# A change to a kernel

A Trainium2 kernel in raw Bass. Each change is traced through the code before it is run; then its result is given, and at the end why.

## The inputs

From the reference program:

~~~python
kernel_name = 'mk_adj_ffn_d2_adj_r2_7ddf5a'
~~~

The reference program's inputs, by name, type and shape:

~~~text
x: float32 [3327, 256]
adj: float32 [3327, 3327]
L0_gnn_weight: float32 [256, 256]
L0_gnn_bias: float32 [256]
L0_gnn_node_w: float32 [256, 1]
L0_gnn_edge_w: float32 [256, 256]
L0_ffn_Wg: float32 [256, 8]
L0_ffn_bg: float32 [8]
L0_ffn_W1: float32 [8, 256, 512]
L0_ffn_W3: float32 [8, 256, 512]
L0_ffn_W2: float32 [8, 512, 256]
L1_gnn_W: float32 [256, 256]
L1_gnn_b: float32 [256]
L1_ffn_gate_w: float32 [8, 256]
L1_ffn_w1: float32 [8, 1024, 256]
L1_ffn_b1: float32 [8, 1024]
L1_ffn_w2: float32 [8, 256, 1024]
L1_ffn_b2: float32 [8, 256]
~~~

## The kernel

This version passes the check below. Parts that the changes do not touch are left out, as marked.

~~~python
import concourse.bass as bass
from concourse import mybir
from contextlib import ExitStack
F32 = mybir.dt.float32
F32R = mybir.dt.float32r
F16 = mybir.dt.float16
BF16 = mybir.dt.bfloat16
I32 = mybir.dt.int32
ALU = mybir.AluOpType
ACT = mybir.ActivationFunctionType
AX = mybir.AxisListType.X
RMAX = bass.bass_isa.ReduceOp.max
RADD = bass.bass_isa.ReduceOp.add
P = 128
N = 3327
T = (N + P - 1) // P
NP = T * P
TAIL = N - (T - 1) * P
TAIL_A = TAIL // 16 * 16
D = 256
KD = D // P
EPS = 1e-5
BIG = 2.0 ** 100
CH = 512
CHUNKS = [(c, min(CH, NP - c)) for c in range(0, NP, CH)]
NC = len(CHUNKS)
GROUPS = [(g, min(4, T - g)) for g in range(0, T, 4)]
NG = len(GROUPS)
GROUP = 2
NT = T // GROUP
assert NT * GROUP == T and GROUP * D == CH
E = 8
H0 = 512
H1 = 1024
PAIRS = 2 * N
S = (PAIRS - E) // P + E
PAIR_ROWS = 2 * NP
def tiles(eng, count, step):
    turns = (count - 2) // 2
    step(0, 0, 0, True, False)
    step(1, 0, 1, True, False)
    with eng.Fori(1, turns) as i:
        step(i * 2, i, 0, False, False)
        step(i * 2 + 1, i, 1, False, False)
    for t in range(2 * turns, count):
        step(t, t // 2, t % 2, False, t == count - 1)
def each(eng, lo, hi, step):
    turns = (hi - lo) // 3
    if turns > 1:
        with eng.Fori(0, turns) as i:
            for j in range(3):
                step(i * 3 + (lo + j))
    else:
        turns = 0
    for t in range(lo + 3 * turns, hi):
        step(t)
def known(t):
    return isinstance(t, int)
class Chain:
    def __init__(self, eng, sem):
        self.eng, self.sem, self.n = eng, sem, 0
    def __call__(self, ins):
        ins.then_inc(self.sem, 1)
        self.n += 1
        self.eng.wait_ge(self.sem, self.n)
class Stage:
    def __init__(self, nc, ctx, name):
        self.nc, self.ctx, self.name, self.sems = nc, ctx, name, []
        ctx.callback(self.end)
    def sb(self, name, shape, dt=F32):
        return self.ctx.enter_context(self.nc.sbuf_tensor(f"{self.name}_{name}", shape, dt))
    def sem(self, name):
        self.sems.append(self.nc.alloc_semaphore(f"{self.name}_{name}"))
        return self.sems[-1]
    def end(self):
        self.nc.clear_and_free_semaphores(self.sems)
        self.nc.all_engine_barrier()
SPANS = [(0, 4), (4, 14), (14, T)]
def load_nodes(sp, X, src, arrived):
    full = src[0:(T - 1) * P, :].rearrange("(t p) d -> p t d", p=P)
    for (lo, hi), sem in zip(SPANS, arrived):
        hi = min(hi, T - 1)
        sp.dma_start(X[:, lo:hi, :], full[:, lo:hi, :]).then_inc(sem, 16)
    base = (T - 1) * P
    sp.dma_start(X[0:TAIL_A, T - 1, :], src[base:base + TAIL_A, :]).then_inc(arrived[-1], 16)
    sp.dma_start(X[TAIL_A:TAIL, T - 1, :], src[base + TAIL_A:N, :]).then_inc(arrived[-1], 16)
# ... lines 87 to 102 left out
def square_root(act, MV, var_ready, std_ready, lo=0, hi=T, nth=1):
    act.wait_ge(var_ready, nth)
    act.activation(MV[:, 3, lo:hi], MV[:, 2, lo:hi], ACT.Sqrt).then_inc(std_ready, 1)
def project(nc, a, bank):
    with ExitStack() as ctx:
        s = Stage(nc, ctx, "proj")
        X = s.sb("x", [P, T, D])
        MV = s.sb("mean_var", [P, 4, T])
        XS = s.sb("normed", [P, 2, D])
        XT = s.sb("normed_t", [P, 2, KD, P])
        EW = s.sb("edge_w", [P, KD, D])
        WN = s.sb("weight_node", [P, KD, D + 1])
        ID = s.sb("identity", [P, P])
        HT, SUP, NL = a["HT"], a["SUP"], a["NL"]
# ... lines 117 to 125 left out
        AT_STEP = {1: 1, 8: 2}
        with nc.Block() as block:
            @block.sync
            def _(sp):
                sp.wait_ge(padded, 1)
                load_nodes(sp, X, a["x"], arrived)
                sp.wait_ge(arrived[-1], 48)
                for t in range(2):
                    sp.dma_start(a["ADJ"][:, t, 0:N], a["adj"][t * P:(t + 1) * P, :]).then_inc(adj_in, 16)
                sp.wait_ge(adj_in, 32)
            @block.gpsimd
            def _(pool):
                pool.memset(ID[:], 0.0).then_inc(consts, 1)
                pool.wait_ge(consts, 1)
                pool.affine_select(out=ID[:], in_=ID[:], compare_op=ALU.not_equal, fill=1.0, base=0,
                                   pattern=[[-1, P]], channel_multiplier=1).then_inc(consts, 1)
            @block.vector
            def _(dve):
                link = Chain(dve, chain)
                dve.memset(X[:, T - 1, :], 0.0).then_inc(padded, 1)
                def statistics(n):
                    lo, hi = SPANS[n]
                    dve.wait_ge(arrived[n], 48 if n == len(SPANS) - 1 else 16)
                    for t in range(lo, hi):
                        dve.bn_stats(a["ST"][:, t, :], X[:, t, :]).then_inc(chain, 1)
                    link.n += hi - lo
                    dve.wait_ge(chain, link.n)
                    row_statistics(dve, link, a["ST"], MV, var_ready, std_ready, lo, hi, n + 1)
                def norm(t):
                    if t >= 2:
                        dve.wait_ge(transposed, t - 1)
                    dve.tensor_scalar(XS[:, t % 2, :], X[:, t, :], MV[:, 0, t:t + 1], MV[:, 1, t:t + 1],
                                      ALU.subtract, ALU.mult).then_inc(normed, 1)
                statistics(0)
                norm(0)
                norm(1)
                for t in range(T):
# ... lines 163 to 166 left out
                    dve.tensor_copy(NL[:, t:t + 1], bank[2 + slot][:, D:D + 1])
                    dve.tensor_tensor(SUP[:, t, 1, :], bank[2 + slot][:, 0:D], SUP[:, t, 0, :].bitcast(F32), ALU.subtract).then_inc(lo_ready, 1)
                    dve.wait_ge(hi_ready, t * 2 + 2)
                    dve.tensor_tensor(HT[:, 1, :, t * P:(t + 1) * P],
                                      bank[4 + slot][:, 0:D].rearrange("p (k n) -> p k n", k=KD),
                                      HT[:, 0, :, t * P:(t + 1) * P].bitcast(F32), ALU.subtract).then_inc(lo_ready, 1)
                    if t in AT_STEP:
                        statistics(AT_STEP[t])
# ... lines 175 to 180 left out
                def copy_t(t):
                    act.wait_ge(transposed, t + 1)
                    if t >= 2:
                        act.wait_ge(projected, t - 1)
                    act.copy(XT[:, t % 2, :, :], bank[t % 2][:, 0:D].rearrange("p (k n) -> p k n", k=KD)).then_inc(xt_ready, 1)
# ... lines 186 to 199 left out
                def flip(t, slot, first):
                    pe.wait_ge(normed, t + 1)
                    if not first:
                        pe.wait_ge(xt_ready, t - 1)
                    for k in range(KD):
                        last = pe.transpose(bank[slot][:, k * P:(k + 1) * P], XS[:, slot, k * P:(k + 1) * P], ID[:])
                    last.then_inc(transposed, 1)
# ... lines 207 to 226 left out
def attend(nc, a, bank):
    HT, SUP, NL = a["HT"], a["SUP"], a["NL"]
    with ExitStack() as ctx:
        s = Stage(nc, ctx, "attn")
        NATT, VAL, NSM = s.sb("node_attention", [P, T]), s.sb("valid", [P, T]), s.sb("node_small", [P, 4])
# ... lines 232 to 234 left out
        ADJ = a["ADJ"]
        NEG = s.sb("mask", [P, 2, NP], BF16)
        SC = s.sb("scores", [P, 2, NP])
        HS = s.sb("h_tile", [P, 2, 2, KD, P], F32R)
        PT = s.sb("probs_t", [P, 2, 2, CH], F32R)
        ID = s.sb("identity", [P, P])
        XB = s.sb("x", [P, 2, D])
        XO = s.sb("x_out", [P, 2, D])
        BB = s.sb("bias", [P, D])
        MX = s.sb("max", [P, 2, NC])
        TAKER = s.sb("wait_taker", [P, 2, NC])
        SM = s.sb("small", [P, 2, 6])
# ... lines 247 to 261 left out
        def rows(dram, t):
            return dram[bass.ds(t * P, P), :]
        EARLY = 2
        def half(slot, g):
            return (slot + g) % 2
        with nc.Block() as block:
# ... lines 268 to 271 left out
                def store(t, slot):
                    sp.wait_ge(out_ready, t + 1)
                    sp.dma_start(rows(a["x1"], t), XO[:, slot, :]).then_inc(x_out[slot], 16)
# ... lines 275 to 297 left out
            def _(pool):
# ... lines 299 to 307 left out
                def node_softmax():
                    pool.wait_ge(mx_ready, 1)
                    pool.partition_all_reduce(NSM[:, 1:2], NSM[:, 0:1], P, RMAX).then_inc(mx_all, 1)
                    pool.wait_ge(e_ready, 1)
                    pool.partition_all_reduce(NSM[:, 3:4], NSM[:, 2:3], P, RADD).then_inc(sum_all, 1)
                def step(t, uses, slot, first, last):
                    if not first:
                        pool.wait_ge(adj_in[slot], uses * 16 + (16 if last else 0))
                        pool.wait_ge(masked, (t - 1) * NC)
                        pool.wait_ge(mask_out[slot], uses * 16)
                    pool.tensor_copy(HS[:, slot, :, :, :].rearrange("p a k n -> p (a k) n"),
                                     HT[:, :, :, bass.ds(t * P, P)].rearrange("p a k n -> p (a k) n").bitcast(F32)).then_inc(h_ready, 1)
                    pool.tensor_scalar(NEG[:, slot, :], ADJ[:, slot, :], BIG, -BIG, ALU.mult, ALU.add).then_inc(mask_ready, 1)
                    if first and slot == 1:
                        node_softmax()
# ... lines 323 to 344 left out
            def _(dve):
                def rest(t, slot, groups):
                    for g in groups:
                        g0, gn = GROUPS[g]
                        dve.wait_ge(hi_ready, t * NG + g + 1)
                        dve.tensor_tensor(PT[:, half(slot, g), 1, 0:gn * P], bank[4 + half(slot, g)][:, 0:gn * P],
                                          PT[:, half(slot, g), 0, 0:gn * P].bitcast(F32), ALU.subtract).then_inc(lo_ready, 1)
                def score(t, slot, first, midway=None):
                    dve.wait_ge(mask_ready, t + 1)
# ... lines 354 to 369 left out
                def step(t, uses, slot, first, last):
# ... lines 371 to 378 left out
                    dve.scalar_tensor_tensor(SM[:, slot, 5:6], SM[:, slot, 4:5], SM[:, slot, 3:4],
                                             NATT[:, bass.ds(t, 1)], ALU.mult, ALU.mult).then_inc(factor, 1)
                    dve.wait_ge(x_in[slot], (uses + 1) * 16 + (16 if last else 0))
                    if not first:
# ... lines 383 to 426 left out
                def flip(t, slot, g, first):
                    g0, gn = GROUPS[g]
                    if not (first and slot == 0 and g < 2):
                        pe.wait_ge(lo_ready, t * NG + g - 1)
                    for j in range(gn):
                        ins = pe.transpose(bank[4 + half(slot, g)][:, j * P:(j + 1) * P],
                                           SC[:, slot, (g0 + j) * P:(g0 + j + 1) * P], ID[:])
                    ins.then_inc(flipped, 1)
                def early(t, slot, first):
                    pe.wait_ge(exp_done, t + 1)
                    for g in range(EARLY):
                        flip(t, slot, g, first)
# ... lines 439 to 464 left out
def combine(nc, a, bank, x_in, gates, x_out, parts):
    with ExitStack() as ctx:
        s = Stage(nc, ctx, "comb1" if parts is not None else "comb2")
        X = s.sb("x", [P, T, D])
        Y = s.sb("y", [P, 2, T, D])
# ... lines 470 to 479 left out
        if parts is not None:
            MV = s.sb("mean_var", [P, 4, T])
        def by_tile(dram):
            return dram.rearrange("(t p) d -> p t d", p=P)
        with nc.Block() as block:
            @block.sync
            def _(sp):
# ... lines 487 to 497 left out
                if parts is None:
                    base = (T - 1) * P
                    sp.dma_start(x_out[base:base + TAIL_A, :], X[0:TAIL_A, T - 1, :]).then_inc(x_stored, 16)
                    sp.dma_start(x_out[base + TAIL_A:N, :], X[TAIL_A:TAIL, T - 1, :]).then_inc(x_stored, 16)
                sp.wait_ge(x_stored, (len(spans) + (2 if parts is None else 0)) * 16)
            @block.vector
            def _(dve):
                link = Chain(dve, chain)
                for n, (lo, hi) in enumerate(spans):
# ... lines 507 to 513 left out
                    if parts is not None:
                        dve.wait_ge(added, n + 1)
                        each(dve, lo, hi, lambda t: dve.bn_stats(a["ST"][:, t, :], X[:, t, :]).then_inc(chain, 1))
                if parts is None:
                    return
# ... lines 519 to 521 left out
                def rest(n):
                    lo, hi = spans[n]
                    dve.wait_ge(hi_ready, n + 1)
                    dve.tensor_tensor(parts[:, lo:hi, 1, :], Y[:, 0, lo:hi, :], parts[:, lo:hi, 0, :], ALU.subtract)
                for n, (lo, hi) in enumerate(spans):
                    each(dve, lo, hi, lambda t: dve.tensor_scalar(
                        Y[:, 0, t, :], X[:, t, :], MV[:, 0, bass.ds(t, 1)], MV[:, 1, bass.ds(t, 1)],
                        ALU.subtract, ALU.mult).then_inc(normed, 1))
                    if n:
                        rest(n - 1)
                rest(len(spans) - 1)
            @block.scalar
            def _(act):
                for n, (lo, hi) in enumerate(spans):
                    for k in range(2):
                        act.wait_ge(y_loaded[k][n], 16)
                        each(act, lo, hi, lambda t: act.mul(Y[:, k, t, :], Y[:, k, t, :], gates[:, k, bass.ds(t, 1)]).then_inc(gated[k], 1))
                if parts is None:
                    return
                square_root(act, MV, var_ready, std_ready)
                for lo, hi in spans:
                    act.wait_ge(normed, hi)
                    act.copy(parts[:, lo:hi, 0, :], Y[:, 0, lo:hi, :]).then_inc(hi_ready, 1)
def route(nc, a, bank, name, x_in, gate_w, gate_b, r, w, X):
    with ExitStack() as ctx:
        s = Stage(nc, ctx, name)
        MV = s.sb("mean_var", [P, 4, T])
        XT = s.sb("normed_t", [P, 2, GROUP, KD, P])
        GW = s.sb("gate_w", [P, KD, E])
        GB = s.sb("gate_b", [P, E])
        ID = s.sb("identity", [P, P])
        ONES = s.sb("ones", [P, P], BF16)
        BEFORE, USED = s.sb("before", [P, P], BF16), s.sb("pair_count", [P, T, E], BF16)
        VAL = s.sb("valid", [P, T])
        IE, IK, IQ = s.sb("iota_expert", [P, E]), s.sb("iota_tile", [P, T]), s.sb("iota_place", [P, P], BF16)
        IS, ROW = s.sb("iota_slot_tile", [P, S], BF16), s.sb("empty_row", [P, S])
        TILE, LOW = s.sb("pair_tile", [P, 2, T], BF16), s.sb("pair_low", [P, 1])
        LG = s.sb("logits", [P, T, E])
        W3D = [s.sb(f"work{i}", [P, T, E]) for i in range(3)]
        OH = [s.sb(f"one_hot{i}", [P, T, E]) for i in range(2)]
        TOP = s.sb("top", [P, 4, T])
        SCAN = [s.sb(f"scan{i}", [P, E, T]) for i in range(3)]
        EX = [s.sb(f"per_expert{i}", [P, E]) for i in range(4)]
        SL, SI, QI = s.sb("slot", [P, 2, T]), s.sb("slot_int", [P, 2, T], I32), s.sb("place_int", [P, 2, T], I32)
        SF, QF = s.sb("slot_tile", [P, 2, T], BF16), s.sb("slot_place", [P, 2, T], BF16)
        OQ, OS = s.sb("hot_place", [P, 2, 2, GROUP, P], BF16), s.sb("hot_tile", [P, 2, 2, GROUP, S], BF16)
        OV = s.sb("hot_value", [P, 2, 2, GROUP, 2, S], BF16)
        EC = s.sb("expert_cmp", [P, S, E])
        V = [s.sb(f"value{i}", [P, S]) for i in range(3)]
# ... lines 571 to 583 left out
        BLOCKS = [(j, k) for j in range(GROUP) for k in range(KD)]
        NCONST = 12 if gate_b is None else 11
        with nc.Block() as block:
            @block.sync
            def _(sp):
                view = x_in.rearrange("(t p) d -> p t d", p=P)
                for sem, (lo, hi) in zip(x_loaded, spans):
                    sp.dma_start(X[:, lo:hi, :], view[:, lo:hi, :]).then_inc(sem, 16)
                sp.wait_ge(x_loaded[-1], 16)
                w.load(sp)
                out = a["xn"].rearrange("(t p) d -> p t d", p=P)
                for lo, hi in spans:
                    sp.wait_ge(normed, hi)
                    sp.dma_start(out[:, lo:hi, :], X[:, lo:hi, :]).then_inc(xn_stored, 16)
                sp.wait_ge(xn_stored, len(spans) * 16)
            @block.gpsimd
            def _(pool):
# ... lines 601 to 623 left out
                def flip(g):
                    pe.wait_ge(normed, (g + 1) * GROUP)
                    if g >= 2:
                        pe.wait_ge(xt_ready, g - 1)
                    for n, (j, k) in enumerate(BLOCKS):
                        last = pe.transpose(bank[g % 2][:, n * P:(n + 1) * P],
                                            X[:, g * GROUP + j, k * P:(k + 1) * P], ID[:])
                    last.then_inc(transposed, 1)
# ... lines 632 to 647 left out
                def invert(t, uses, slot, first, last):
                    pe.wait_ge(hot_ready, t + 1)
                    for n in range(2 * GROUP):
                        k, j = divmod(n, GROUP)
                        ins = pe.matmul(bank[0][:, 0:2 * S], OQ[:, slot, k, j, :], OV[:, slot, k, j, :, :].rearrange("p v s -> p (v s)"),
                                        start=first and slot == 0 and n == 0, stop=last and n == 2 * GROUP - 1)
                    ins.then_inc(hot_used, 1)
# ... lines 655 to 661 left out
                def copy_t(t, uses, slot, first, last):
                    act.wait_ge(transposed, t + 1)
                    if not first:
                        act.wait_ge(gated, t - 1)
                    act.copy(XT[:, slot, :, :, :].rearrange("p j k n -> p (j k n)"), bank[slot][:, :]).then_inc(xt_ready, 1)
# ... lines 667 to 670 left out
            def _(dve):
# ... lines 672 to 675 left out
                def norm(t):
                    dve.tensor_scalar(X[:, t, :], X[:, t, :], MV[:, 0, bass.ds(t, 1)], MV[:, 1, bass.ds(t, 1)],
                                      ALU.subtract, ALU.mult).then_inc(normed, 1)
                for sem, (lo, hi) in zip(x_loaded, spans):
                    dve.wait_ge(sem, 16)
# ... lines 681 to 685 left out
                def per_tile(v):
                    return v.unsqueeze(2).to_broadcast([P, T, E])
                def per_expert(v):
                    return v.unsqueeze(1).to_broadcast([P, T, E])
                A, B, C = (w[:] for w in W3D)
                m = [TOP[:, 0, :], TOP[:, 1, :]]
                rest = LG[:]
                for k in range(2):
# ... lines 694 to 698 left out
                    if k == 0:
                        link(dve.scalar_tensor_tensor(C, OH[0][:], -3.0e38, rest, ALU.mult, ALU.add))
                        rest = C
                dve.tensor_tensor(TOP[:, 2, :], m[1], m[0], ALU.subtract).then_inc(diff_ready, 1)
                link(dve.tensor_tensor(B, OH[0][:], OH[1][:], ALU.add))
                dve.tensor_tensor(USED[:], B, per_tile(VAL[:]), ALU.mult).then_inc(used_ready, 1)
# ... lines 705 to 754 left out
                def hot(t, uses, slot, first, last):
                    if not first:
                        dve.wait_ge(hot_used, t - 1)
                    def of(v):
                        return lambda n: v[:, :, bass.ds(t * GROUP, GROUP)].unsqueeze(3).to_broadcast([P, 2, GROUP, n])
                    def row(v, n):
                        return v[:].unsqueeze(1).unsqueeze(1).to_broadcast([P, 2, GROUP, n])
                    dve.tensor_tensor(OS[:, slot], row(IS, S), of(SF)(S), ALU.is_equal).then_inc(tile_hot, 1)
                    dve.tensor_tensor(OQ[:, slot], row(IQ, P), of(QF)(P), ALU.is_equal)
                    dve.wait_ge(tile_hot, t + 1)
                    dve.tensor_tensor(OV[:, slot, :, :, 0, :], OS[:, slot], of(TILE)(S), ALU.mult)
                    dve.tensor_scalar(OV[:, slot, :, :, 1, :], OS[:, slot], LOW[:], None, ALU.mult).then_inc(hot_ready, 1)
# ... lines 767 to 779 left out
class Weights:
    def __init__(self, nc, keep, name, w_in, w_out, b_in=None, b_out=None):
        s = Stage(nc, keep, name)
        self.w_in, self.w_out, self.b_in, self.b_out = w_in, w_out, b_in, b_out
        self.WI, self.WO = s.sb("w_in", [P, KD, w_in.shape[2]]), s.sb("w_out", list(w_out.shape))
        self.in_loaded, self.out_loaded = s.sem("w_in_loaded"), s.sem("w_out_loaded")
        if b_in is not None:
            self.BI, self.BO = s.sb("b_in", list(b_in.shape)), s.sb("b_out", [P, E * D])
            self.b_loaded = s.sem("b_loaded")
    def load(self, sp):
        for k in range(KD):
            sp.dma_start(self.WI[:, k, :], self.w_in[:, k, :]).then_inc(self.in_loaded, 16)
        sp.dma_start(self.WO[:], self.w_out).then_inc(self.out_loaded, 16)
        if self.b_in is not None:
            sp.dma_start(self.BI[:], self.b_in).then_inc(self.b_loaded, 16)
            sp.dma_start(self.BO[:], self.b_out.partition_broadcast(P)).then_inc(self.b_loaded, 16)
def experts(nc, a, bank, name, w, H, r):
    gated = w.b_in is None
    KH = H // P
    HB = H // CH
    WIN = 2 * H if gated else H
    assert WIN == 2 * CH
    WI, WO = w.WI, w.WO
    with ExitStack() as ctx:
        s = Stage(nc, ctx, name)
        ID = s.sb("identity", [P, P])
        XG = s.sb("x_gathered", [P, 2, D])
        TAKER = s.sb("wait_taker", [P, 2, 2])
        ZERO = s.sb("zero", [NP - N, D])
        XT = s.sb("x_t", [P, 2, 2, KD, P], F32R)
        GATE = s.sb("silu_or_gelu", [P, HB, CH])
        HH = s.sb("hidden", [P, H])
        HTT = s.sb("hidden_t", [P, 2, KH, P], F32R)
        WIP, WOP = s.sb("w_in_parts", [P, 2, KD, WIN], F32R), s.sb("w_out_parts", [P, 2, KH, D], F32R)
        DVE_TAKER = s.sb("dve_wait_taker", [P, 1])
        YS = s.sb("y", [P, 2, D])
        TOKS, DSTS = s.sb("tok", [P, 2], I32), s.sb("dst", [P, 2], I32)
        zeroed, pad_stored = s.sem("zeroed"), s.sem("pad_stored")
        consts = s.sem("identity_ready")
        tok_ready, dst_ready = s.sem("tok_ready"), s.sem("dst_ready")
        gathered = [s.sem(f"gathered{i}") for i in range(2)]
        scattered = [s.sem(f"scattered{i}") for i in range(2)]
        x_flipped, xt_hi, xt_ready = s.sem("x_transposed"), s.sem("xt_hi"), s.sem("xt_ready")
        w_in_hi, w_in_ready = s.sem("w_in_hi"), s.sem("w_in_ready")
        w_out_hi, w_out_ready = s.sem("w_out_hi"), s.sem("w_out_ready")
        gelu_ready, ht_hi = s.sem("gelu_ready"), s.sem("hidden_t_hi")
        first_done, silu_ready, h_ready = s.sem("first_product"), s.sem("silu_ready"), s.sem("hidden_ready")
        h_flipped, ht_ready = s.sem("hidden_transposed"), s.sem("hidden_t_ready")
        second_done, y_ready = s.sem("second_product"), s.sem("y_ready")
        h_bank = [bank[1], bank[6]]
        def ahead(t, uses, slot, n):
            if known(t) and not 0 <= t + n < S:
                return None
            return t + n, uses + (slot + n) // 2, (slot + n) % 2
        def reused(t):
            return not known(t) or t >= 2
        def expert_of(eng, t):
            return eng.value_load(r["expert"][0:1, bass.ds(t, 1)], min_val=0, max_val=E - 1)
        with nc.Block() as block:
            @block.sync
            def _(sp):
                sp.wait_ge(zeroed, 1)
                for k in range(2):
                    sp.dma_start(a["y"][k * NP + N:k * NP + NP, :], ZERO[:]).then_inc(pad_stored, 16)
                sp.wait_ge(pad_stored, 32)
            @block.gpsimd
            def _(pool):
# ... lines 847 to 851 left out
                def gather(t, uses, slot):
                    if reused(t):
                        pool.wait_ge(x_flipped, t - 1)
                    pool.tensor_copy(TOKS[:, slot:slot + 1], r["tok"][:, bass.ds(t, 1)]).then_inc(tok_ready, 1)
                    pool.wait_ge(tok_ready, t + 1)
                    pool.tensor_tensor(TAKER[:, 0, slot:slot + 1], ID[:, 0:1], ID[:, 0:1], ALU.add)
                    pool.indirect_dma_start(out=XG[:, slot, :], out_offset=None, in_=a["xn"],
                                            in_offset=bass.IndirectOffsetOnAxis(ap=TOKS[:, slot:slot + 1], axis=0)
                                            ).then_inc(gathered[slot], 16)
                def scatter(t, uses, slot):
                    if reused(t):
                        pool.wait_ge(scattered[slot], uses * 16)
                    pool.tensor_copy(DSTS[:, slot:slot + 1], r["dst"][:, bass.ds(t, 1)]).then_inc(dst_ready, 1)
                    pool.wait_ge(dst_ready, t + 1)
                    pool.wait_ge(y_ready, t + 1)
                    pool.tensor_tensor(TAKER[:, 1, slot:slot + 1], ID[:, 0:1], ID[:, 0:1], ALU.add)
                    pool.indirect_dma_start(out=a["y"], out_offset=bass.IndirectOffsetOnAxis(ap=DSTS[:, slot:slot + 1], axis=0),
                                            in_=YS[:, slot, :], in_offset=None).then_inc(scattered[slot], 16)
                def step(t, uses, slot, first, last):
                    if nxt := ahead(t, uses, slot, 2):
                        gather(*nxt)
                    if before := ahead(t, uses, slot, -1):
                        scatter(*before)
                    if last:
                        scatter(t, uses, slot)
# ... lines 877 to 883 left out
            def _(pe):
                PARTS = ((0, 0), (0, 1), (1, 0))
                def flip_x(t, uses, slot):
                    pe.wait_ge(gathered[slot], (uses + 1) * 16)
                    if not known(t) or t >= 1:
                        pe.wait_ge(xt_ready, t)
                    for k in range(KD):
                        ins = pe.transpose(bank[0][:, k * P:(k + 1) * P], XG[:, slot, k * P:(k + 1) * P], ID[:])
                    ins.then_inc(x_flipped, 1)
                def first_layer(t, uses, slot):
                    pe.wait_ge(xt_ready, t + 1)
                    if reused(t):
                        pe.wait_ge(h_ready, t - 1)
                    for b in range(2):
                        pe.wait_ge(w_in_ready, t * 2 + b + 1)
                        for n, (xp, wp) in enumerate(PARTS):
                            for k in range(KD):
                                ins = pe.matmul(bank[2 + 2 * slot + b][:, :], XT[:, slot, xp, k, :],
                                                WIP[:, wp, k, b * CH:(b + 1) * CH],
                                                start=n == 0 and k == 0, stop=n == 2 and k == KD - 1)
                        ins.then_inc(first_done, 1)
                def flip_hidden(t, uses, slot):
                    pe.wait_ge(h_ready, t + 1)
                    for j in range(HB):
                        if not known(t) or t * HB + j >= 2:
                            pe.wait_ge(ht_ready, t * HB + j - 1)
                        for k in range(4):
                            ins = pe.transpose(h_bank[slot if HB == 1 else j][:, k * P:(k + 1) * P],
                                               HH[:, (4 * j + k) * P:(4 * j + k + 1) * P], ID[:])
                        ins.then_inc(h_flipped, 1)
                def second_layer(t, uses, slot):
                    if not known(t) or t >= 1:
                        pe.wait_ge(y_ready, t)
                    for c in range(2):
                        pe.wait_ge(w_out_ready, t * 2 + c + 1)
                        if c < HB:
                            pe.wait_ge(ht_ready, t * HB + c + 1)
                        for n, (hp, wp) in enumerate(PARTS):
                            for k in range(c * KH // 2, (c + 1) * KH // 2):
                                ins = pe.matmul(bank[7][:, 0:D], HTT[:, hp, k, :], WOP[:, wp, k, :],
                                                start=n == 0 and k == 0, stop=n == 2 and k == KH - 1)
                    ins.then_inc(second_done, 1)
                def step(t, uses, slot, first, last):
                    flip_hidden(t, uses, slot)
                    if nxt := ahead(t, uses, slot, 1):
                        first_layer(*nxt)
                    if nxt := ahead(t, uses, slot, 2):
                        flip_x(*nxt)
                    second_layer(t, uses, slot)
                pe.wait_ge(consts, 2)
# ... lines 934 to 938 left out
            def _(act):
                def copy_x(t, uses, slot):
                    act.wait_ge(x_flipped, t + 1)
                    if reused(t):
                        act.wait_ge(first_done, (t - 1) * 2)
                    act.copy(XT[:, slot, 0, :, :], bank[0][:, 0:D].rearrange("p (k n) -> p k n", k=KD)).then_inc(xt_hi, 1)
                def silu(t, uses, slot):
                    act.wait_ge(first_done, t * 2 + 1)
                    if not known(t) or t >= 1:
                        act.wait_ge(h_ready, t)
                    act.activation(GATE[:, 0, :], bank[2 + 2 * slot][:, :], ACT.Silu).then_inc(silu_ready, 1)
                def hidden_out(t, uses, slot):
                    e = None if gated else expert_of(act, t)
                    for j in range(HB):
# ... lines 953 to 962 left out
                        if not known(t) or t >= 1:
                            act.wait_ge(second_done, t)
                        act.copy(HTT[:, 0, 4 * j:4 * j + 4, :],
                                 (src[:, :] if gated else GATE[:, j, :]).rearrange("p (k n) -> p k n", n=P)).then_inc(ht_hi, 1)
                def step(t, uses, slot, first, last):
                    hidden_out(t, uses, slot)
                    nxt = ahead(t, uses, slot, 1)
                    if gated and nxt:
                        silu(*nxt)
                    if nxt := ahead(t, uses, slot, 2):
                        copy_x(*nxt)
                copy_x(0, 0, 0)
                copy_x(1, 0, 1)
# ... lines 976 to 981 left out
            def _(dve):
                def hidden(t, uses, slot):
                    if gated:
                        dve.wait_ge(silu_ready, t + 1)
                        dve.wait_ge(first_done, t * 2 + 2)
                    if not known(t) or t >= 1:
                        dve.wait_ge(h_flipped, t * HB)
                    if gated:
                        ins = dve.tensor_tensor(HH[:], GATE[:, 0, :], bank[3 + 2 * slot][:, :], ALU.mult)
                    else:
                        for b in range(2):
                            dve.wait_ge(first_done, t * 2 + b + 1)
                            ins = dve.tensor_copy(HH[:, b * CH:(b + 1) * CH], bank[2 + 2 * slot + b][:, :])
                    ins.then_inc(h_ready, 1)
                def x_rest(t, uses, slot):
                    dve.wait_ge(xt_hi, t + 1)
                    dve.tensor_tensor(XT[:, slot, 1, :, :], bank[0][:, 0:D].rearrange("p (k n) -> p k n", k=KD),
                                      XT[:, slot, 0, :, :].bitcast(F32), ALU.subtract).then_inc(xt_ready, 1)
                def hidden_rest(t, uses, slot):
                    for j in range(HB):
                        src = h_bank[slot][:, :] if gated else GATE[:, j, :]
                        dve.wait_ge(ht_hi, t * HB + j + 1)
                        dve.tensor_tensor(HTT[:, 1, 4 * j:4 * j + 4, :], src.rearrange("p (k n) -> p k n", n=P),
                                          HTT[:, 0, 4 * j:4 * j + 4, :].bitcast(F32), ALU.subtract).then_inc(ht_ready, 1)
                def split(halves, hi, ready, t, reusable=None):
                    for c, (parts, weights) in enumerate(halves):
                        if reusable:
                            dve.wait_ge(*reusable(c))
                            dve.memset(DVE_TAKER[:], 0.0)
                        dve.tensor_copy(parts[:, 0, :, :], weights).then_inc(hi, 1)
                        dve.wait_ge(hi, t * 2 + c + 1)
                        dve.tensor_tensor(parts[:, 1, :, :], weights, parts[:, 0, :, :].bitcast(F32), ALU.subtract).then_inc(ready, 1)
                experts_of = [dve.alloc_register(f"{name}_expert_of_tile_{n}_on") for n in range(3)]
                def split_if_new(halves_of, hi, ready, reusable, t, n):
                    with dve.If_ne(experts_of[n], experts_of[n - 1]):
                        split(halves_of(expert_of(dve, t)), hi, ready, t, reusable)
                    with dve.Else():
                        dve.sem_inc(hi, 2)
                        dve.sem_inc(ready, 2)
                def w_in_of(e):
                    return [(WIP[:, :, :, b * CH:(b + 1) * CH], WI[:, :, bass.ds(e * WIN + b * CH, CH)]) for b in range(2)]
                def w_out_of(e):
                    return [(WOP[:, :, c * KH // 2:(c + 1) * KH // 2, :], WO[:, c * KH // 2:(c + 1) * KH // 2, bass.ds(e * D, D)])
                            for c in range(2)]
                def split_w_in(t, n):
                    split_if_new(w_in_of, w_in_hi, w_in_ready, lambda b: (first_done, t * 2 + (b - 1)), t, n)
                def split_w_out(t, n):
                    split_if_new(w_out_of, w_out_hi, w_out_ready, lambda c: (second_done, t), t, n)
                def result(t, uses, slot):
                    e = None if gated else expert_of(dve, t)
                    dve.wait_ge(second_done, t + 1)
                    if reused(t):
                        dve.wait_ge(scattered[slot], uses * 16)
                    if gated:
                        dve.tensor_copy(YS[:, slot, :], bank[7][:, 0:D]).then_inc(y_ready, 1)
                    else:
                        dve.tensor_tensor(YS[:, slot, :], bank[7][:, 0:D], w.BO[:, bass.ds(e * D, D)], ALU.add).then_inc(y_ready, 1)
                def load_expert(n, t):
                    dve.reg_load(experts_of[n], r["expert"][0:1, bass.ds(t, 1)])
                def step(t, uses, slot, first, last):
                    dve.reg_mov(experts_of[0], experts_of[1])
                    dve.reg_mov(experts_of[1], experts_of[2])
                    if nxt := ahead(t, uses, slot, 2):
                        load_expert(2, nxt[0])
                    hidden_rest(t, uses, slot)
                    if nxt := ahead(t, uses, slot, 1):
                        hidden(*nxt)
                    if nxt := ahead(t, uses, slot, 2):
                        x_rest(*nxt)
                        split_w_in(nxt[0], 2)
                    result(t, uses, slot)
                    if nxt := ahead(t, uses, slot, 1):
                        split_w_out(nxt[0], 1)
                e = expert_of(dve, 0)
                dve.wait_ge(w.in_loaded, KD * 16)
                split(w_in_of(e), w_in_hi, w_in_ready, 0)
                x_rest(0, 0, 0)
                x_rest(1, 0, 1)
                dve.wait_ge(w.out_loaded, 16)
                split(w_out_of(e), w_out_hi, w_out_ready, 0)
                if not gated:
                    dve.wait_ge(w.b_loaded, 32)
                hidden(0, 0, 0)
                load_expert(1, 0)
                load_expert(2, 1)
                split_w_in(1, 2)
                tiles(dve, S, step)
def neighbours(nc, a, bank, XH):
    GS = [(g, min(8, T - g)) for g in range(0, T, 8)]
    G = len(GS)
    assert G % 2 == 0
    with ExitStack() as ctx:
        s = Stage(nc, ctx, "nbr")
        NEG = s.sb("mask", [P, 2, NP], BF16)
        ID, IDF = s.sb("identity", [P, P], BF16), s.sb("identity_f32", [P, P])
        AT = s.sb("adj_t", [P, 2, 8 * P], F16)
        WT = s.sb("w_t", [P, KD, D])
        BB = s.sb("bias", [P, D])
        XB, XO = s.sb("x", [P, 2, D]), s.sb("x_out", [P, 2, D])
        AGH, AG = s.sb("sum_hi", [P, 2, D]), s.sb("sum", [P, 2, D])
        AGT = s.sb("sum_t", [P, 2, KD, P])
        PRE = s.sb("before_relu", [P, 2, D])
# ... lines 1084 to 1092 left out
        bf = [bank[i][:, :].bitcast(BF16) for i in range(2)]
        with nc.Block() as block:
            @block.sync
            def _(sp):
                def store(t, slot):
                    sp.wait_ge(x_ready, t + 1)
                    sp.dma_start(a["x3"][bass.ds(t * P, P), :], XO[:, slot, :]).then_inc(x_stored[slot], 16)
                def step(t, uses, slot, first, last):
                    if not first:
                        sp.wait_ge(flipped, (t - 1) * G)
                    sp.dma_start(NEG[:, slot, :], a["mask"][t, :, :]).then_inc(mask_in[slot], 16)
                    if not first:
                        store(t - 2, slot)
                    sp.dma_start(XB[:, slot, :], a["x2"][bass.ds(t * P, P), :]).then_inc(x_loaded[slot], 16)
                tiles(sp, T, step)
                store(T - 2, 0)
# ... lines 1109 to 1112 left out
            def _(pool):
                for n, i in enumerate((ID, IDF)):
                    pool.memset(i[:], 0.0).then_inc(consts, 1)
                    pool.wait_ge(consts, 2 * n + 1)
                    pool.affine_select(out=i[:], in_=i[:], compare_op=ALU.not_equal, fill=1.0, base=0,
                                       pattern=[[-1, P]], channel_multiplier=1).then_inc(consts, 1)
            @block.tensor
            def _(pe):
                def flip(t, uses, slot, g, first):
                    g0, gn = GS[g]
                    if g == 0:
                        pe.wait_ge(mask_in[slot], (uses + 1) * 16)
                    if not (first and slot == 0 and g < 2):
                        pe.wait_ge(at_ready if g % 2 == 0 else at_odd, t * (G // 2) + g // 2)
                    for j in range(gn):
                        ins = pe.transpose(bf[g % 2][:, j * P:(j + 1) * P], NEG[:, slot, (g0 + j) * P:(g0 + j + 1) * P], ID[:])
                    ins.then_inc(flipped, 1)
                def multiply(t, slot, g):
                    g0, gn = GS[g]
                    pe.wait_ge(at_ready if g % 2 == 0 else at_odd, t * (G // 2) + g // 2 + 1)
                    for j in range(gn):
                        ins = pe.matmul(bank[2 + slot][:, :], AT[:, g % 2, j * P:(j + 1) * P],
                                        XH[:, g0 + j, :, :].rearrange("p a d -> p (a d)"), start=g0 + j == 0, stop=g0 + j == T - 1)
                    ins.then_inc(used, 1)
                def finish(t, slot, first):
                    pe.wait_ge(ag_ready, t + 1)
                    if not first:
                        pe.wait_ge(x_ready, t - 1)
                    for k in range(KD):
                        ins = pe.transpose(bank[4 + slot][:, k * P:(k + 1) * P], AG[:, slot, k * P:(k + 1) * P], IDF[:])
                    ins.then_inc(ag_flipped, 1)
                def project_out(t, slot):
                    pe.wait_ge(agt_ready, t + 1)
                    for k in range(KD):
                        ins = pe.matmul(bank[6 + slot][:, 0:D], AGT[:, slot, k, :], WT[:, k, :], start=k == 0, stop=k == KD - 1)
                    ins.then_inc(out_done, 1)
# ... lines 1149 to 1173 left out
                def even(t, slot, g, first):
                    act.wait_ge(flipped, t * G + g + 1)
                    if not (first and slot == 0 and g < 2):
                        act.wait_ge(used, t * G + g - 1)
                    w = GS[g][1] * P
                    act.activation(AT[:, 0, 0:w], bf[0][:, 0:w], ACT.Copy, bias=1.0, scale=1.0 / BIG).then_inc(at_ready, 1)
                def tail(t, slot, first):
                    act.wait_ge(used, (t + 1) * G)
                    if not first:
                        act.wait_ge(ag_ready, t - 1)
                    act.copy(AGH[:, slot, :], bank[2 + slot][:, 0:D]).then_inc(hi_ready, 1)
                def flip_out(t, slot, first):
                    act.wait_ge(ag_flipped, t + 1)
                    if not first:
                        act.wait_ge(out_done, t - 1)
                    act.copy(AGT[:, slot, :, :], bank[4 + slot][:, 0:D].rearrange("p (k n) -> p k n", k=KD)).then_inc(agt_ready, 1)
                def step(t, uses, slot, first, last):
                    for g in range(0, G, 2):
                        even(t, slot, g, first)
                        if g == 0 and not (first and slot == 0):
                            tail(t - 1, 1 - slot, first)
                    if not (first and slot == 0):
                        flip_out(t - 1, 1 - slot, first)
                    if last:
                        tail(t, slot, False)
                        flip_out(t, slot, False)
# ... lines 1200 to 1202 left out
                def odd(t, slot, g, first):
                    if not (first and slot == 0 and g < 2):
                        dve.wait_ge(used, t * G + g - 1)
                    dve.wait_ge(flipped, t * G + g + 1)
                    w = GS[g][1] * P
                    dve.tensor_scalar(AT[:, 1, 0:w], bf[1][:, 0:w], 1.0 / BIG, 1.0, ALU.mult, ALU.add).then_inc(at_odd, 1)
                def add(t, slot, first):
                    dve.wait_ge(hi_ready, t + 1)
                    if not first:
                        dve.wait_ge(ag_flipped, t - 1)
                    dve.tensor_tensor(AG[:, slot, :], bank[2 + slot][:, D:2 * D], AGH[:, slot, :], ALU.add).then_inc(ag_ready, 1)
                def finish(t, uses, slot, first):
                    dve.wait_ge(out_done, t + 1)
                    dve.tensor_tensor(PRE[:, slot, :], bank[6 + slot][:, 0:D], BB[:], ALU.add).then_inc(pre_ready, 1)
                    dve.wait_ge(x_loaded[slot], (uses + 1) * 16)
                    if not first:
                        dve.wait_ge(x_stored[slot], uses * 16)
                        dve.wait_ge(sums_ready, t - 1)
                    dve.wait_ge(pre_ready, t + 1)
                    dve.scalar_tensor_tensor(XO[:, slot, :], PRE[:, slot, :], 0.0, XB[:, slot, :], ALU.max, ALU.add).then_inc(x_ready, 1)
                    dve.wait_ge(x_ready, t + 1)
                    dve.bn_stats(a["ST"][:, t, :], XO[:, slot, :]).then_inc(sums_ready, 1)
                def step(t, uses, slot, first, last):
                    very_first = first and slot == 0
                    if not very_first:
                        add(t - 1, 1 - slot, first)
                    odd(t, slot, 1, first)
                    odd(t, slot, 3, first)
                    if not very_first:
                        finish(t - 1, uses - (1 - slot), 1 - slot, first)
                    if last:
                        add(t, slot, False)
                        finish(t, uses, slot, False)
                tiles(dve, T, step)
def build(nc, x, adj, weight, bias, node_w, edge_w, wg, bg, w13, w2, w_t, b, gate_t, w1_t, b1, w2_t, b2, out, stop=99):
    with ExitStack() as ctx:
        bank = [ctx.enter_context(nc.psum_tensor(f"bank{i}", [P, CH], F32)) for i in range(8)]
        def dram(name, shape, dt=F32):
            return nc.dram_tensor(name, shape, dt, kind="Internal").ap()
        def routing(name, keep):
            t = lambda what, shape, dt: keep.enter_context(nc.sbuf_tensor(f"{name}_{what}", shape, dt))
            return dict(gates=t("gates", [P, 2, T], F32), tok=t("tok", [P, S], I32), dst=t("dst", [P, S], I32),
                        expert=t("expert", [P, S], I32))
# ... lines 1246 to 1250 left out
        a["ST"] = ctx.enter_context(nc.sbuf_tensor("row_sums", [P, T, 6], F32))
        with ExitStack() as keep:
            a["ADJ"] = keep.enter_context(nc.sbuf_tensor("adj_tile", [P, 2, NP], F32))
            a["HT"] = keep.enter_context(nc.sbuf_tensor("h_t", [P, 2, KD, NP], F32R))
            a["SUP"] = keep.enter_context(nc.sbuf_tensor("support", [P, T, 2, D], F32R))
            a["NL"] = keep.enter_context(nc.sbuf_tensor("node_logits", [P, T], F32))
            project(nc, a, bank)
            attend(nc, a, bank)
        for layer, (x_in, gate, gate_b, weights, H) in enumerate((
                (a["x1"], wg, bg, (w13, w2), H0), (a["x3"], gate_t, None, (w1_t, w2_t, b1, b2), H1))):
            with ExitStack() as keep:
                r = routing(f"route{layer}", keep)
                with ExitStack() as while_used:
                    w = Weights(nc, while_used, f"w{layer}", *weights)
                    with ExitStack() as normed:
                        X = normed.enter_context(nc.sbuf_tensor(f"x_normed{layer}", [P, T, D], F32))
                        route(nc, a, bank, f"gate{layer}", x_in, gate, gate_b, r, w, X)
                    experts(nc, a, bank, f"ffn{layer}", w, H, r)
                if layer == 0:
                    XH = keep.enter_context(nc.sbuf_tensor("normed_parts", [P, T, 2, D], F16))
# ... lines 1271 to 1274 left out
def layout(i):
    import numpy as np
    def blocks(w):
        e, n, m = w.shape
        return np.ascontiguousarray(w.reshape(e, n // P, P, m).transpose(2, 1, 0, 3).reshape(P, n // P, e * m))
    w13 = np.concatenate([i["L0_ffn_W1"], i["L0_ffn_W3"]], axis=2)
    return dict(
        x=i["x"], adj=i["adj"], weight=i["L0_gnn_weight"], bias=i["L0_gnn_bias"], node_w=i["L0_gnn_node_w"],
        edge_w=i["L0_gnn_edge_w"], wg=blocks(i["L0_ffn_Wg"][None]), bg=i["L0_ffn_bg"], w13=blocks(w13),
        w2=blocks(i["L0_ffn_W2"]), w_t=blocks(i["L1_gnn_W"].T[None]), b=i["L1_gnn_b"],
        gate_t=blocks(i["L1_ffn_gate_w"].T[None]), w1_t=blocks(i["L1_ffn_w1"].transpose(0, 2, 1)),
        b1=i["L1_ffn_b1"].reshape(E * H1 // P, P).T, w2_t=blocks(i["L1_ffn_w2"].transpose(0, 2, 1)), b2=i["L1_ffn_b2"].reshape(-1))
def kernel(**inputs):
# ... lines 1288 to 1292 left out
    for name, value in layout({k: np.asarray(v) for k, v in inputs.items()}).items():
        value = np.ascontiguousarray(value)
        arrays[f"in_{name}"] = value
        args.append(nc.dram_tensor(f"in_{name}", value.shape, mybir.dt.from_np(value.dtype), kind="ExternalInput").ap())
    out = nc.dram_tensor("out_0", (N, D), F32, kind="ExternalOutput").ap()
# ... lines 1298 to 1301 left out
~~~

## The check

Each version is built for the chip and then run in the instruction-level simulator with its race detector on. The run must end, and the outputs must be finite and agree with the reference within bounds. A version can fail by a data race, a semaphore race, a deadlock, NaN or inf, wrong values, a read of memory that it has not written, or a refusal by the build. The simulator fills memory that was never written with NaN and refuses most reads of bytes that still belong to an earlier tile. The race detector takes semaphore waits and drains, with what follows from them, as order. Queue order serves between TensorE's matmuls and transposes, except in the row-tile case below; on another engine it does not order a compute instruction's write after an earlier compute instruction's read, whatever the distance. It also counts as data races, when nothing orders them, two engines on one PSUM bank and 32-partition quadrant, reads included; two matmuls from different row tiles of one tiling mode into one bank and quadrant; and two Pool instructions in which different Q7 cores both read or both write the same 16 partitions, the cores being counted from each operand's start partition. A wait on an engine's compute instruction covers its earlier compute instructions. Most reads of SBUF or PSUM bytes last written under another tensor's name are refused, padding included.

## Change 1, to the kernel above

~~~diff
--- before.py
+++ after.py
@@ -1003,8 +1003,9 @@
                         dve.wait_ge(ht_hi, t * HB + j + 1)
                         dve.tensor_tensor(HTT[:, 1, 4 * j:4 * j + 4, :], src.rearrange("p (k n) -> p k n", n=P),
                                           HTT[:, 0, 4 * j:4 * j + 4, :].bitcast(F32), ALU.subtract).then_inc(ht_ready, 1)
-                def split(halves, hi, ready, t, reusable=None):
-                    for c, (parts, weights) in enumerate(halves):
+                def split(halves, hi, ready, t, reusable=None, which=(0, 1)):
+                    for c in which:
+                        parts, weights = halves[c]
                         if reusable:
                             dve.wait_ge(*reusable(c))
                             dve.memset(DVE_TAKER[:], 0.0)
@@ -1012,19 +1013,19 @@
                         dve.wait_ge(hi, t * 2 + c + 1)
                         dve.tensor_tensor(parts[:, 1, :, :], weights, parts[:, 0, :, :].bitcast(F32), ALU.subtract).then_inc(ready, 1)
                 experts_of = [dve.alloc_register(f"{name}_expert_of_tile_{n}_on") for n in range(3)]
-                def split_if_new(halves_of, hi, ready, reusable, t, n):
+                def split_if_new(halves_of, hi, ready, reusable, t, n, which=(0, 1)):
                     with dve.If_ne(experts_of[n], experts_of[n - 1]):
-                        split(halves_of(expert_of(dve, t)), hi, ready, t, reusable)
+                        split(halves_of(expert_of(dve, t)), hi, ready, t, reusable, which)
                     with dve.Else():
-                        dve.sem_inc(hi, 2)
-                        dve.sem_inc(ready, 2)
+                        dve.sem_inc(hi, len(which))
+                        dve.sem_inc(ready, len(which))
                 def w_in_of(e):
                     return [(WIP[:, :, :, b * CH:(b + 1) * CH], WI[:, :, bass.ds(e * WIN + b * CH, CH)]) for b in range(2)]
                 def w_out_of(e):
                     return [(WOP[:, :, c * KH // 2:(c + 1) * KH // 2, :], WO[:, c * KH // 2:(c + 1) * KH // 2, bass.ds(e * D, D)])
                             for c in range(2)]
-                def split_w_in(t, n):
-                    split_if_new(w_in_of, w_in_hi, w_in_ready, lambda b: (first_done, t * 2 + (b - 1)), t, n)
+                def split_w_in(t, n, which=(0, 1)):
+                    split_if_new(w_in_of, w_in_hi, w_in_ready, lambda b: (first_done, t * 2 + (b - 1)), t, n, which)
                 def split_w_out(t, n):
                     split_if_new(w_out_of, w_out_hi, w_out_ready, lambda c: (second_done, t), t, n)
                 def result(t, uses, slot):
@@ -1044,11 +1045,13 @@
                     if nxt := ahead(t, uses, slot, 2):
                         load_expert(2, nxt[0])
                     hidden_rest(t, uses, slot)
+                    if nxt := ahead(t, uses, slot, 2):
+                        split_w_in(nxt[0], 2, (0,))
                     if nxt := ahead(t, uses, slot, 1):
                         hidden(*nxt)
                     if nxt := ahead(t, uses, slot, 2):
                         x_rest(*nxt)
-                        split_w_in(nxt[0], 2)
+                        split_w_in(nxt[0], 2, (1,))
                     result(t, uses, slot)
                     if nxt := ahead(t, uses, slot, 1):
                         split_w_out(nxt[0], 1)
~~~

### Trace

1. The hunks in order.
   - `split` gains `which=(0, 1)` and iterates `for c in which: parts, weights = halves[c]`. It touches WIP or WOP, WI or WO, DVE_TAKER and the `hi`/`ready` semaphores.
   - `split_if_new` passes `which`; its Else arm adds `len(which)` to `hi` and `ready`.
   - `split_w_in` takes `which`; `split_w_out` is unchanged and keeps both halves.
   - `step` on VectorE: half 0 of the w_in split for tile t+2 moves to between `hidden_rest(t)` and `hidden(t+1)`; half 1 stays after `x_rest(t+2)`.

2. Semaphore counts. Before, each tile added 2 to `w_in_hi` and 2 to `w_in_ready`. Now half 0 adds 1 and half 1 adds 1, in either arm. Inside `split`, `dve.wait_ge(hi, t * 2 + c + 1)`: for t=2, c=0 it waits for 5. Prologue: `split(w_in_of(e), ..., 0)` gives 2, `split_w_in(1, 2)` gives 4, then half 0 of tile 2 gives 5 and half 1 gives 6. The counts agree, and one engine does all increments. If half 0 goes through Else, the sem_inc is a sequencer step. Both halves read the same registers, `experts_of[2]` and `experts_of[1]`, written before in the step by `reg_mov` and `load_expert(2, nxt[0])`, and nothing rewrites them between the two halves. Both halves take the same arm.

3. The wait for half 0. `reusable(0)` for tile t' = t+2 is `(first_done, t'*2 - 1)` = 2t+3. `first_done` rises by 2 per tile in `first_layer`: tile u, b=0 gives 2u+1, b=1 gives 2u+2. So 2t+3 means tile t+1's b=0 product is complete, the last reader of WIP columns 0 to CH before tile t+2. Half 1: 2t+4, tile t+1's b=1. Each half is released by its own last reader.

4. Does the moved wait form a cycle? At VectorE step t, half 0 needs `first_done >= 2t+3`, that is `first_layer(t+1)`, b=0, on TensorE. TensorE's step t is `flip_hidden(t)`, `first_layer(t+1)`, `flip_x(t+2)`, `second_layer(t)`.
   - `flip_hidden(t)` waits `h_ready >= t+1`: `hidden(t)`, issued in VectorE step t-1 (or the prologue for t=0). It also waits `ht_ready >= t*HB + j - 1`. For HB=2, j=1 that is 2t: step t-1's `hidden_rest`. For HB=1 it is t-1. All earlier.
   - `first_layer(t+1)` waits `xt_ready >= t+2`: `x_rest(t+1)`, in step t-1. `reused`: `h_ready >= t`, from `hidden(t-1)`. `w_in_ready >= 2(t+1)+1`: tile t+1's half 0, issued in VectorE step t-1 (or prologue for t=0). For b=1, `w_in_ready >= 2t+4`, step t-1's half 1.
   
   No wait in `first_layer(t+1)` needs `hidden(t+1)` or `x_rest(t+2)`. TensorE must first finish step t-1's `second_layer(t-1)`, which waits `y_ready >= t-1`, `w_out_ready >= 2(t-1)+2` and `ht_ready >= (t-1)*HB + HB`. These come from step t-2's `result` and `split_w_out`, and step t-1's `hidden_rest`. `flip_x(t+1)` waits `xt_ready >= t+1` and a gather. All precede the new wait on VectorE.

5. The scalar engine: does it owe anything? `hidden_rest(t)` already waits `ht_hi` before the moved split, as before. `first_layer(t+1)` names no scalar semaphore directly; `xt_ready` follows `xt_hi`, already consumed. With gating, the slot bank is released by `h_ready >= t`, a VectorE increment of step t-2. In the ungated layer, part of `hidden_out` is hidden; it feeds `ht_hi` for `hidden_rest(t)`, whose wait stood before already. Can VectorE stalling in half 0 block the scalar engine in a manner that blocks TensorE's b=0? `first_layer(t+1)` follows `flip_hidden(t)`, whose waits are on VectorE semaphores already counted. No return path through the scalar engine.

6. GpSimd: `gather(t+2)` waits `x_flipped >= t+1`, and `flip_x(t+2)` stands after `first_layer(t+1)` in TensorE's order, so it is not needed for b=0. `flip_x(t+1)` at TensorE step t-1 needs gather t+1, issued at GpSimd step t-1 before `scatter(t-2)`, preceded by `scatter(t-3)` needing `y_ready` of t-3. Older work; closed.

7. Trip numbers. Prologue: tile 0 and tile 1 split whole; `split_w_in(1, 2)` needs `first_done >= 1` and 2, tile 0. The first lines of TensorE's prologue that issue tile 0 are left out, but that code is unchanged. Step 0: half 0 of tile 2 waits 3, `first_layer(1)` b=0. It needs `w_in_ready >= 3`, given by the prologue. Middle step t=20: waits 43; `first_layer(21)` b=0 posts 2*21+1 = 43. Step S-2: `ahead(…, 2)` is None for a known t, so both halves vanish together, as `load_expert` does. In `tiles`, S=(6654-8)//128+8 = 51+8 = 59; `turns`=(59-2)//2=28, the loop covers t=2..57 with t a register expression, and known t=58 is last. In the loop `ahead` is not None even for t=57, where t+2=59=S.

8. Question: at t=57 inside the loop, is tile 59 out of range? Correcting step 7: turns bounds `Fori(1, turns)`, so i runs 1..27 and t covers 2..55; the tail is `range(56, 59)`. t=55 gives t+2=57, in range. Known t=56 gives 58; 57 and 58 give None. Good.

9. Races of the moved writes. Half 0 writes WIP[:, :, :, 0:CH]. The previous VectorE access to these bytes: tile t+1's half 0 at step t-1, whose final write `ready` was awaited by TensorE's b=0 matmuls, whose `first_done` is now awaited. Even if t+1 took Else, the last real split's `ready` count was awaited earlier by TensorE, and `first_done` covers it. The `hi` wait orders hi write before the tensor_tensor, which reads it.
   With half 0's Else taken for tile t+1 while step t takes the If arm: `w_in_ready` is cumulative, only VectorE raises it, in order.

10. Can the Else's sequencer increment outrun an engine increment and satisfy a wait early? Sequencer instructions need not wait for earlier engine instructions to complete. Take tile t+1 split (If), then tile t+2 half 0 Else. The Else arm has no `first_done` wait. `w_in_ready` target for tile t+1's half 1 is 2t+4; after half 0 subtract of t+1 completes (2t+3), an Else sem_inc of tile t+2 half 0 could add one while t+1's half 1 subtract is still in flight. What stands between them? In step t-1: `result`, `split_w_out(t)`, then in step t `hidden_rest(t)` waiting `ht_hi`, then the Else. Previously also `hidden(t+1)`, with its `first_done >= 2t+4` wait, which implies tile t+1's b=1 matmuls and so its `w_in_ready`. The move removed that barrier for half 0's sem_inc.

11. Is anything else ordering it? After half 1 of tile t+1 comes `result(t-1)`, waiting `second_done >= t`, TensorE's `second_layer(t-1)`, which stands before `first_layer(t+1)` and so says nothing of that subtract. But `result` issues an engine write raising `y_ready` after the subtract, and a wait on an engine's compute instruction covers its earlier compute ones. In step t, `hidden_rest(t)` waits `ht_hi >= t*HB + 1`. The scalar copy that posts it reads the result of `flip_hidden(t)`, and does `act.wait_ge(second_done, t)`: that is `second_layer(t-1)`, which waits `y_ready >= t-1`, from `result(t-2)`, before that subtract. `flip_hidden(t)` waits `h_ready >= t+1`, `hidden(t)`, in step t-1, issued before half 1 of t+1. None covers the subtract.

12. Other cover: `split_w_out(t, 1)` in step t-1 runs after. In its If arm, `dve.wait_ge(hi, ...)` awaits a VectorE copy later than the subtract, which covers it. But If for w_out(t) compares tiles t and t-1; the case is tile t+1 new, tile t same as t-1 or not. When tile t+1 is the first of its expert, tile t usually is not, so w_out(t) takes Else: no cover. Then tile t+2 equal to t+1 takes Else for half 0: `sem_inc(ready, 1)` unordered with the pending subtract of tile t+1's half 1, and TensorE's `w_in_ready >= 2t+4` may be met by either. With about 6654/8 pairs per expert, some six or seven tiles each, this sequence arises at every expert change. The prior code's `hidden(t+1)` wait, `first_done >= 2t+4`, preceded both increments.

13. The hi semaphore likewise: its next If waits come far later. The `hi` wait for half 1 of t+1 occurs before the Else, so it is safe.

14. Weighing. No deadlock, no space change, values right if VectorE is in fact in time. The fault predicted is the wait on `w_in_ready` at 2t+4 being met by the early Else increment rather than by the subtract that writes WIP's low part half 1: a semaphore race, with the dependent data race on WIP behind it. Whether the detector treats a sequencer increment as following earlier engine completions is the one open point; the Trainium skill's PSUM page says a sequencer-only instruction's increment may fire while the earlier engine instruction is in flight. The forecast is a semaphore race.

Verdict before the run: it fails with a semaphore race (chance of passing: 30 in 100).

### Result

The version failed with a semaphore race.

~~~text
SemaphoreRace: DVE (I-4181) increments semaphore 115:ffn0_w_in_ready from 16 to 17 and is not ordered after PE (I-3552)'s wait for it >= 16, which can be met by DVE (I-4355) (incremented it to 16) and also by this update: on hardware the wait may pass after either.
~~~

## Trying a fix

Step 12 found this fault. The update from 16 to 17 is tile 8's half 0, taken through Else; the wait for 16 is `first_layer(7)`'s, b=1; the increment to 16 is tile 7's half 1. The `Else` must wait for all earlier `ready` increments.

~~~diff
--- before.py
+++ after.py
@@ -1018,4 +1018,5 @@
                         split(halves_of(expert_of(dve, t)), hi, ready, t, reusable, which)
                     with dve.Else():
+                        dve.wait_ge(ready, t * 2 + which[0])
                         dve.sem_inc(hi, len(which))
                         dve.sem_inc(ready, len(which))
~~~

Each tile adds 2 to `ready`, so before half `which[0]` the total is exactly `t * 2 + which[0]`, 16 here. All of those increments come earlier from VectorE itself, so the wait cannot deadlock and the next increment follows the ones TensorE counted. The If arm already has its `hi` wait. `split_w_out` gains a wait that `result` already implies. The risk left is a hazard of the earlier half 0 that the first message hid. Chance of passing: 86 in 100.

The patched version passed the check.

The run confirms that a wait for the earlier `ready` increments in the `Else` arm removes the race, and that no second fault shows in the simulator; the patched version was not run on a chip. The patch cures the fault and keeps both parts of the moved split. The new wait adds no needed order for half 1 or `split_w_out`. The try's "taken through Else" is inferred: the message names no arm.

## Why change 1 failed

The rule behind the message is this: an increment that a `>=` wait did not count, and that could meet it in place of one that it counted, has to be ordered after that wait, or after the increments that it counted. Before the change `hidden(t+1)` stood ahead of both halves, and its `dve.wait_ge(first_done, t * 2 + 2)`, 2t+4 for that tile, held them until TensorE had passed its own wait on `w_in_ready`. The new `Else` wait supplies the other order.

A chip can be harmed: the Trainium skill's PSUM page says a sequencer-only increment may fire while an earlier engine instruction is in flight, so TensorE could read stale WIP.

The trace in hindsight. The forecast was right. Steps 10 to 12 decided it.

Step 7's "the loop covers t=2..57" is false; it covers 2..55, as step 8 corrects. Step 12's "at every expert change" is too wide: the sequence needs tile t+2 on the same expert as t+1, and tile t on the same as t-1. Its tiles-per-expert figure was a guess. Step 9's "only VectorE raises it, in order" is false, as step 10 shows: one engine's queue raises the counter, but its `sem_inc` may land before an earlier engine increment.

The patched version changes only the `Else` arm and passes, so the racing increment was that arm's, which settles step 14's doubt: the checker does not take the earlier completion as order here. Step 5 leaned on the partly omitted `hidden_out`.

To carry over. When one of two increments to a shared counter moves ahead of a wait, check that it still comes after each wait that does not count it, or else after the increments that such a wait counted, in the arm that only does `sem_inc` too; a wait on the counter itself in that arm can supply the second order.
